# A change to a kernel

A Trainium2 kernel in Tile. Each change is traced through the code before it is run; then its result is given, and at the end why.

## The inputs

From the reference program:

~~~python
kernel_name = 'mk_xattn_ffn_d1_seqx_r4_11aa29'
~~~

The reference program's inputs, by name, type and shape:

~~~text
x: float32 [8, 512, 256]
ctx_2048: float32 [8, 512, 512]
mask_BxS2_fk1: float32 [8, 512]
L0_xattn_W_src: float32 [512, 512]
L0_xattn_b_src: float32 [512]
L0_xattn_W_tgt: float32 [256, 256]
L0_xattn_b_tgt: float32 [256]
L0_xattn_W_out: float32 [256, 512]
L0_xattn_b_out: float32 [256]
L0_ffn_gate_w: float32 [16, 256]
L0_ffn_w_gate: float32 [16, 256, 128]
L0_ffn_w_up: float32 [16, 256, 128]
L0_ffn_w_down: float32 [16, 128, 256]
L0_ffn_sw_gate: float32 [256, 128]
L0_ffn_sw_up: float32 [256, 128]
L0_ffn_sw_down: float32 [128, 256]
~~~

## The kernel

This version passes the check below.

~~~python
import math
from contextlib import ExitStack
import concourse.bass as bass
import concourse.tile as tile
from concourse import mybir
from concourse.masks import make_identity
from concourse._compat import with_exitstack
F32 = mybir.dt.float32
F32R = mybir.dt.float32r
F16 = mybir.dt.float16
BF16 = mybir.dt.bfloat16
I32 = mybir.dt.int32
AF = mybir.ActivationFunctionType
ALU = mybir.AluOpType
AX = mybir.AxisListType
PSUM = bass.MemoryType.PSUM
DRAM = bass.MemoryType.DRAM
@with_exitstack
def kernel_body(
    ctx: ExitStack,
    tc: tile.TileContext,
    x: bass.AP,
    cx: bass.AP,
    mask: bass.AP,
    W_src: bass.AP,
    b_src: bass.AP,
    W_tgt: bass.AP,
    b_tgt: bass.AP,
    W_out: bass.AP,
    b_out: bass.AP,
    gate_w: bass.AP,
    w_gate: bass.AP,
    w_up: bass.AP,
    w_down: bass.AP,
    sw_gate: bass.AP,
    sw_up: bass.AP,
    sw_down: bass.AP,
    out: bass.AP,
):
    nc = tc.nc
    P = 128
    B, S, D = x.shape
    CS = cx.shape[2]
    NH = 8
    HD = D // NH
    NT = S // P
    KC = CS // P
    E, _, H = w_gate.shape
    NE = E + 1
    TOPK = 8
    SCALE = 1.0 / math.sqrt(HD)
    LSH = 10.0 * math.log(2.0)
    NEG = -1.0e30
    EPS = 1e-5
    NSLOT = 8
    VW = 97
    WN = 1536
    FB = 1
    const = ctx.enter_context(tc.tile_pool(name="const", bufs=1))
    dram = ctx.enter_context(tc.tile_pool(name="dram", bufs=2, space=DRAM))
    small = ctx.enter_context(tc.tile_pool(name="small", bufs=2))
    ident = const.tile([P, P], F32, name="ident")
    make_identity(nc, ident)
    lsh = const.tile([P, 1], F32, name="lsh")
    nc.vector.memset(lsh, LSH)
    def rsqrt(dst, src, n, parts=P):
        half = small.tile([P, 8], F32, tag="rs_h", name="rs_h")[:parts, :n]
        tmp = small.tile([P, 8], F32, tag="rs_t", name="rs_t")[:parts, :n]
        itm = small.tile([P, 8], I32, tag="rs_i", name="rs_i")[:parts, :n]
        nc.vector.tensor_scalar(half, src, -0.5, None, ALU.mult)
        nc.vector.tensor_scalar(itm, src.bitcast(I32), 1, None, ALU.logical_shift_right)
        nc.vector.tensor_scalar(dst.bitcast(I32), itm, -1, 0x5F3759DF, ALU.mult, ALU.add)
        for _ in range(3):
            nc.vector.tensor_tensor(tmp, dst, dst, ALU.mult)
            nc.vector.tensor_tensor(tmp, tmp, half, ALU.mult)
            nc.vector.scalar_tensor_tensor(dst, tmp, 1.5, dst, ALU.add, ALU.mult)
    def ln_stats(xb):
        st = small.tile([P, NT, 6], F32, tag="ln_st", name="ln_st")
        mv = small.tile([P, NT, 2], F32, tag="ln_mv", name="ln_mv")
        ve = small.tile([P, NT], F32, tag="ln_ve", name="ln_ve")
        rs = small.tile([P, NT], F32, tag="ln_rs", name="ln_rs")
        for c in range(NT):
            nc.vector.bn_stats(st[:, c, :], xb[:, c, :])
            nc.vector.bn_aggr(mv[:, c, :], st[:, c, :])
        nc.vector.tensor_scalar(ve, mv[:, :, 1], EPS, None, ALU.add)
        rsqrt(rs, ve, NT)
        return mv, rs
    def split(hi, lo, src, hi_eng="act", lo_eng="dve"):
        if hi_eng == "act":
            nc.scalar.copy(hi, src)
        elif hi_eng == "dve":
            nc.vector.tensor_copy(hi, src)
        else:
            nc.gpsimd.tensor_scalar(hi, src, 1.0, None, ALU.mult)
        eng = nc.vector if lo_eng == "dve" else nc.gpsimd
        eng.tensor_tensor(lo, src, hi.bitcast(F32), ALU.subtract)
    def mm3(ps, lh, ll, rh, rl, start, stop):
        nc.tensor.matmul(ps, ll, rh, start=start, stop=False)
        nc.tensor.matmul(ps, lh, rl, start=False, stop=False)
        nc.tensor.matmul(ps, lh, rh, start=False, stop=stop)
    gwh = const.tile([P, 2, E], F32R, name="gwh")
    gwl = const.tile([P, 2, E], F32R, name="gwl")
    wpool = ctx.enter_context(tc.tile_pool(name="wpool", bufs=1))
    ap = ctx.enter_context(tc.tile_pool(name="ap", bufs=1))
    psS = ctx.enter_context(tc.tile_pool(name="psS", bufs=2, space=PSUM))
    pso = ctx.enter_context(tc.tile_pool(name="pso", bufs=1, space=PSUM))
    psm = ctx.enter_context(tc.tile_pool(name="psm", bufs=1, space=PSUM))
    psy = ctx.enter_context(tc.tile_pool(name="psy", bufs=1, space=PSUM))
    psg = ctx.enter_context(tc.tile_pool(name="psgu", bufs=1, space=PSUM))
    def misc(name):
        return psm.tile([P, 512], F32, tag="misc", name=name)
    def row(name, dt=F32, parts=P):
        return ap.tile([P, S], dt, tag="row", name=name, bufs=4)[:parts, :]
    def stage(name):
        return ap.tile([P, S], F32R, tag="stage", name=name, bufs=4)
    def n4(name):
        return ap.tile([P, NT, D], F32, tag="n4", name=name, bufs=2)
    xt = {}
    cxt = {}
    def load_x(b):
        xt[b] = ap.tile([P, NT, D], F32, tag="x", name=f"x{b}", bufs=3)
        nc.sync.dma_start(xt[b], x[b].rearrange("(c p) d -> p c d", p=P))
    def load_ctx(b):
        t = []
        for g in range(2):
            th = ap.tile([P, 2, CS], F32, tag="cx", name=f"cx{b}{g}", bufs=2)
            nc.sync.dma_start(th, cx[b, g * 256 : (g + 1) * 256, :].rearrange("(c p) f -> p c f", p=P))
            t += [th[:, 0, :], th[:, 1, :]]
        cxt[b] = t
    wsh = wpool.tile([P, KC, 2 * D], F32R, name="wsh")
    wsl = wpool.tile([P, KC, 2 * D], F32R, name="wsl")
    wth = wpool.tile([P, 2, D], F32R, name="wth")
    wtl = wpool.tile([P, 2, D], F32R, name="wtl")
    woh = wpool.tile([P, 4, D], F32R, name="woh")
    wol = wpool.tile([P, 4, D], F32R, name="wol")
    bkc = wpool.tile([P, 2], F32, name="bkc")
    bvc = wpool.tile([P, 2], F32, name="bvc")
    bqc = wpool.tile([P, 2], F32, name="bqc")
    bob = wpool.tile([P, D], F32, name="bob")
    mrow = dram.tile([B, S], F32, name="mrow", bufs=1)
    wdr = dram.tile([NE, P, WN], F32, name="wdr", bufs=1)
    load_x(0)
    load_ctx(0)
    wt_n = ap.tile([P, 2, D], F32, tag="x", name="wt_n", bufs=3)
    nc.sync.dma_start(wt_n, W_tgt.rearrange("(c p) f -> p c f", p=P))
    ws_n = []
    for g in range(2):
        t = n4(f"ws_n{g}").rearrange("p c d -> p (c d)").rearrange("p (c f) -> p c f", c=2)
        nc.sync.dma_start(t, W_src[g * 256 : (g + 1) * 256, :].rearrange("(c p) f -> p c f", p=P))
        ws_n += [t[:, 0, :], t[:, 1, :]]
    wo_n = ap.tile([P, 2, 2 * D], F32, tag="x", name="wo_n", bufs=3)
    nc.sync.dma_start(wo_n, W_out.rearrange("(c p) f -> p c f", p=P))
    with nc.allow_non_contiguous_dma("bias columns"):
        nc.sync.dma_start(bkc, b_src[0:D].rearrange("(c p) -> p c", p=P))
        nc.sync.dma_start(bvc, b_src[D : 2 * D].rearrange("(c p) -> p c", p=P))
        nc.sync.dma_start(bqc, b_tgt.rearrange("(c p) -> p c", p=P))
    nc.sync.dma_start(bob, b_out.unsqueeze(0).to_broadcast([P, D]))
    m8 = row("m8", parts=B)
    nc.sync.dma_start(m8, mask)
    nc.vector.tensor_scalar(m8, m8, 0.0, NEG, ALU.is_equal, ALU.mult)
    nc.sync.dma_start(mrow, m8)
    gw_n = row("gw_n", parts=E)[:, :D]
    nc.sync.dma_start(gw_n, gate_w)
    kst = [ap.tile([99, S], F32R, name=f"kst{i}") for i in range(NSLOT)]
    qst = [ap.tile([99, S], F32R, name=f"qst{i}") for i in range(NSLOT)]
    for i in range(NSLOT):
        nc.gpsimd.memset(kst[i][96:99, :].bitcast(F32), 1.0)
        nc.gpsimd.memset(qst[i][96:99, :].bitcast(F32), 1.0)
    v3s = [ap.tile([P, NT, NH, VW], BF16, name=f"v3_{i}") for i in range(2)]
    for i in range(2):
        nc.gpsimd.memset(v3s[i][:, :, :, HD : HD + 1], 1.0)
    def transposed(name, ins, n):
        ps = misc(name)
        for i, a in enumerate(ins):
            nc.tensor.transpose(ps[:, i * P : (i + 1) * P], a, ident)
        return ps[:, :n]
    for ic in range(2):
        ps = transposed(f"wtT{ic}", [wt_n[:, oc, ic * P : (ic + 1) * P] for oc in range(2)], D)
        split(wth[:, ic, :], wtl[:, ic, :], ps)
    for ic in range(KC):
        ps = transposed(f"wsT{ic}", [ws_n[oc][:, ic * P : (ic + 1) * P] for oc in range(4)], 2 * D)
        split(wsh[:, ic, :], wsl[:, ic, :], ps)
    for ic in range(4):
        ps = transposed(f"woT{ic}", [wo_n[:, oc, ic * P : (ic + 1) * P] for oc in range(2)], D)
        split(woh[:, ic, :], wol[:, ic, :], ps)
    onesf = row("onesf")[:, :P]
    nc.vector.memset(onesf, 1.0)
    bvf = row("bvf")[:, :D]
    bvh = stage("bvh")[:, :D]
    bvl = stage("bvl")[:, :D]
    for c in range(2):
        nc.vector.tensor_scalar(bvf[:, c * P : (c + 1) * P], onesf, bvc[:, c : c + 1], None, ALU.mult)
    split(bvh, bvl, bvf)
    psb = misc("psb")
    for c in range(2):
        mm3(psb[:, :D], bvh[:, c * P : (c + 1) * P], bvl[:, c * P : (c + 1) * P], woh[:, 2 + c, :], wol[:, 2 + c, :], c == 0, c == 1)
    nc.vector.tensor_tensor(bob, psb[:, :D], bob, ALU.add)
    gsq = row("gsq", parts=E)[:, :D]
    gss = small.tile([E, 1], F32, name="gss")
    grs = small.tile([E, 1], F32, name="grs")
    nc.vector.tensor_tensor(gsq, gw_n, gw_n, ALU.mult)
    nc.vector.tensor_reduce(gss, gsq, AX.X, ALU.add)
    nc.vector.tensor_scalar(gss, gss, 1e-24, None, ALU.max)
    rsqrt(grs, gss, 1, E)
    nc.vector.tensor_scalar(gw_n, gw_n, grs, None, ALU.mult)
    psgw = misc("psgw")
    for c in range(2):
        nc.tensor.transpose(psgw[:, c * E : (c + 1) * E], gw_n[:, c * P : (c + 1) * P], ident[:E, :E])
    split(gwh.rearrange("p c e -> p (c e)"), gwl.rearrange("p c e -> p (c e)"), psgw[:, : 2 * E])
    def prep_w(e):
        sg, su, sd = (w_gate[e], w_up[e], w_down[e]) if e < E else (sw_gate, sw_up, sw_down)
        raw = row(f"raw{e}")
        r4 = raw.rearrange("p (k j h) -> p k j h", k=2, j=2)
        rawd = row(f"rawd{e}")[:, :D]
        nc.sync.dma_start(r4[:, :, 0, :], sg.rearrange("(k p) h -> p k h", p=P))
        nc.sync.dma_start(r4[:, :, 1, :], su.rearrange("(k p) h -> p k h", p=P))
        nc.sync.dma_start(rawd, sd)
        w = wtile(f"wp{e}")
        split(w[:, 0:512], w[:, 512:1024], raw)
        split(w[:, 1024:1280], w[:, 1280:1536], rawd)
        nc.sync.dma_start(wdr[e], w.bitcast(F32))
    def wtile(name):
        return ap.tile([P, WN], F32R, tag="w", name=name, bufs=3)
    st = {}
    def prep_x(b):
        xb = xt[b]
        mv, rs = ln_stats(xb)
        xn = n4(f"xn{b}")
        for c in range(NT):
            nc.vector.tensor_scalar(xn[:, c, :], xb[:, c, :], mv[:, c, 0:1], rs[:, c : c + 1], ALU.subtract, ALU.mult)
        xh = ap.tile([P, 2, S], F32R, tag="xh", name=f"xh{b}")
        xl = ap.tile([P, 2, S], F32R, tag="xl", name=f"xl{b}")
        for k in range(2):
            ps = transposed(f"xT{b}{k}", [xn[:, c, k * P : (k + 1) * P] for c in range(NT)], S)
            split(xh[:, k, :], xl[:, k, :], ps)
        for c in range(NT):
            nc.gpsimd.tensor_tensor(xb[:, c, :], xb[:, c, :], bob, ALU.add)
        st[b] = {"xh": xh, "xl": xl}
    def prep_ctx(b):
        t = cxt[b]
        ch = ap.tile([P, KC, S], F32R, tag="ch", name=f"ch{b}")
        cl = ap.tile([P, KC, S], F32R, tag="cl", name=f"cl{b}")
        for c in range(NT):
            ps = transposed(f"cT{b}{c}", [t[c][:, k * P : (k + 1) * P] for k in range(KC)], S)
            p3 = ps.rearrange("p (k s) -> p k s", k=KC)
            split(ch[:, :, c * P : (c + 1) * P], cl[:, :, c * P : (c + 1) * P], p3)
        st[b]["ch"], st[b]["cl"] = ch, cl
    def slot(b, h):
        return (b * NH + h) % NSLOT
    def proj_q(b, m):
        s = st[b]
        mb = row(f"mb{b}{m}")
        nc.sync.dma_start(mb, mask[b : b + 1, :].to_broadcast([P, S]))
        ps = misc(f"q{b}{m}")
        for k in range(2):
            mm3(ps, wth[:, k, m * P : (m + 1) * P], wtl[:, k, m * P : (m + 1) * P], s["xh"][:, k, :], s["xl"][:, k, :], k == 0, k == 1)
        nc.vector.scalar_tensor_tensor(mb, ps, bqc[:, m : m + 1], mb, ALU.add, ALU.mult)
        qh = stage(f"qh{b}{m}")
        ql = stage(f"ql{b}{m}")
        split(qh, ql, mb, "act", "pool")
        for j in range(4):
            sl = slot(b, 4 * m + j)
            r = slice(j * HD, (j + 1) * HD)
            nc.sync.dma_start(qst[sl][0:32, :].bitcast(F32), qh[r, :].bitcast(F32))
            nc.sync.dma_start(qst[sl][32:64, :].bitcast(F32), qh[r, :].bitcast(F32))
            nc.sync.dma_start(qst[sl][64:96, :].bitcast(F32), ql[r, :].bitcast(F32))
    def proj_k(b, m):
        s = st[b]
        ps = misc(f"k{b}{m}")
        for k in range(KC):
            mm3(ps, wsh[:, k, m * P : (m + 1) * P], wsl[:, k, m * P : (m + 1) * P], s["ch"][:, k, :], s["cl"][:, k, :], k == 0, k == KC - 1)
        kh = stage(f"kh{b}{m}")
        kl = stage(f"kl{b}{m}")
        nc.scalar.activation(kh, ps, AF.Identity, bias=bkc[:, m : m + 1])
        nc.vector.scalar_tensor_tensor(kl, ps, bkc[:, m : m + 1], kh.bitcast(F32), ALU.add, ALU.subtract)
        for j in range(4):
            sl = slot(b, 4 * m + j)
            r = slice(j * HD, (j + 1) * HD)
            nc.sync.dma_start(kst[sl][0:32, :].bitcast(F32), kh[r, :].bitcast(F32))
            nc.sync.dma_start(kst[sl][32:64, :].bitcast(F32), kl[r, :].bitcast(F32))
            nc.sync.dma_start(kst[sl][64:96, :].bitcast(F32), kh[r, :].bitcast(F32))
            nc.sync.dma_start(kst[sl][96:97, :].bitcast(F32), mrow[b : b + 1, :])
    def proj_v(b, g):
        s = st[b]
        ps = misc(f"v{b}{g}")
        for i in range(2):
            c = 2 * g + i
            for k in range(KC):
                mm3(ps[:, i * D : (i + 1) * D], s["ch"][:, k, c * P : (c + 1) * P], s["cl"][:, k, c * P : (c + 1) * P], wsh[:, k, D : 2 * D], wsl[:, k, D : 2 * D], k == 0, k == KC - 1)
        v3 = v3s[b % 2]
        pv = ps.rearrange("p (i h d) -> p i h d", i=2, h=NH)
        cs = slice(2 * g, 2 * g + 2)
        b1 = v3[:, cs, :, 0:HD]
        b2 = v3[:, cs, :, HD + 1 : 2 * HD + 1]
        b3 = v3[:, cs, :, 2 * HD + 1 : 3 * HD + 1]
        r1 = row(f"vr{b}{g}").rearrange("p (i h d) -> p i h d", i=2, h=NH)
        nc.scalar.copy(b1, pv)
        nc.vector.tensor_tensor(r1, pv, b1, ALU.subtract)
        nc.vector.tensor_copy(b2, r1)
        nc.gpsimd.tensor_tensor(b3, r1, b2, ALU.subtract)
    def out_proj(b, nm, lh, ll, wk):
        xb = xt[b]
        for g in range(2):
            ps = misc(f"{nm}{b}{g}")
            for i in range(2):
                c = 2 * g + i
                for k in range(2):
                    mm3(ps[:, i * D : (i + 1) * D], lh[k][:, c * P : (c + 1) * P], ll[k][:, c * P : (c + 1) * P], woh[:, wk + k, :], wol[:, wk + k, :], k == 0, k == 1)
            xg = xb[:, 2 * g : 2 * g + 2, :].rearrange("p c d -> p (c d)")
            nc.vector.tensor_tensor(xg, ps, xg, ALU.add)
    def xpart(b):
        s = st[b]
        out_proj(b, "xo", [s["xh"][:, k, :] for k in range(2)], [s["xl"][:, k, :] for k in range(2)], 0)
    def scores_max(b, h):
        sl = slot(b, h)
        if h % 4 == 0:
            st[b][f"nm{h // 4}"] = small.tile([P, NT, 4], F32, tag="nm", name=f"nm{b}{h}")
        nm = st[b][f"nm{h // 4}"]
        for c in range(NT):
            ps = psS.tile([P, S], F32, tag="s", name=f"s1_{b}{h}{c}")
            nc.tensor.matmul(ps, qst[sl][0:97, c * P : (c + 1) * P], kst[sl][0:97, :], start=True, stop=True)
            nc.vector.tensor_reduce(nm[:, c, h % 4 : h % 4 + 1], ps, AX.X, ALU.max, negate=True)
    def max_rows(b, g):
        nm = st[b][f"nm{g}"]
        mx = small.tile([P, NT, 4, 2], F32R, tag="mx", name=f"mx{b}{g}")
        nc.vector.tensor_copy(mx[:, :, :, 0], nm)
        nc.vector.tensor_tensor(mx[:, :, :, 1], nm, mx[:, :, :, 0].bitcast(F32), ALU.subtract)
        ps = misc(f"mT{b}{g}")
        for c in range(NT):
            nc.tensor.transpose(ps[:8, c * P : (c + 1) * P], mx[:, c].rearrange("p h j -> p (h j)").bitcast(F32), ident)
        mt = row(f"mt{b}{g}", F32, 8)
        nc.scalar.copy(mt.bitcast(F32R), ps[:8, :])
        for j in range(4):
            nc.sync.dma_start(qst[slot(b, 4 * g + j)][97:99, :].bitcast(F32), mt[2 * j : 2 * j + 2, :])
    def probs(b, h):
        sl = slot(b, h)
        P4 = []
        for c in range(NT):
            ps = psS.tile([P, S], F32, tag="s", name=f"s2_{b}{h}{c}")
            nc.tensor.matmul(ps, kst[sl][0:99, c * P : (c + 1) * P], qst[sl][0:99, :], start=True, stop=True)
            p32 = row(f"p32_{b}{h}{c}")
            ph = ap.tile([P, S], F16, tag="ph", name=f"ph_{b}{h}{c}", bufs=6)
            pl = ap.tile([P, S], F16, tag="pl", name=f"pl_{b}{h}{c}", bufs=6)
            nc.scalar.activation(p32, ps, AF.Exp, bias=lsh, scale=SCALE)
            nc.scalar.activation(ph, ps, AF.Exp, bias=lsh, scale=SCALE)
            nc.gpsimd.tensor_tensor(pl, p32, ph, ALU.subtract)
            P4.append((ph, pl))
        return P4
    def attend(b, h, P4):
        s = st[b]
        v3 = v3s[b % 2]
        if h == 0:
            s["on"] = n4(f"on{b}")
        on = s["on"]
        po = pso.tile([P, NT, P], F32, tag="o", name=f"o{b}{h}")
        for k, (ph, pl) in enumerate(P4):
            for c in range(NT):
                nc.tensor.matmul(po[:, c, 0:VW], ph[:, c * P : (c + 1) * P], v3[:, k, h, :], start=(k == 0 and c == 0), stop=False, skip_group_check=True)
                nc.tensor.matmul(po[:, c, 0 : 2 * HD + 1], pl[:, c * P : (c + 1) * P], v3[:, k, h, 0 : 2 * HD + 1], start=False, stop=(k == NT - 1), skip_group_check=True)
        oc = ap.tile([P, NT, VW], F32, tag="oc", name=f"oc{b}{h}", bufs=2)
        nc.scalar.copy(oc, po[:, :, 0:VW])
        r = small.tile([P, NT, 1], F32, tag="orc", name=f"orc{b}{h}")
        nc.vector.reciprocal(r, oc[:, :, HD : HD + 1])
        t = ap.tile([P, NT, HD], F32, tag="ot", name=f"ot{b}{h}", bufs=2)
        nc.vector.tensor_tensor(t, oc[:, :, HD + 1 : 2 * HD + 1], oc[:, :, 2 * HD + 1 : VW], ALU.add)
        nc.vector.tensor_tensor(t, t, oc[:, :, 0:HD], ALU.add)
        nc.vector.tensor_tensor(on[:, :, h * HD : (h + 1) * HD], t, r.to_broadcast([P, NT, HD]), ALU.mult)
    def finish(b):
        on = st[b]["on"]
        oh, ol = [], []
        for k in range(2):
            ps = transposed(f"oT{b}{k}", [on[:, c, k * P : (k + 1) * P] for c in range(NT)], S)
            oh.append(stage(f"oh{b}{k}"))
            ol.append(stage(f"ol{b}{k}"))
            split(oh[k], ol[k], ps)
        out_proj(b, "oo", oh, ol, 2)
    fs = {}
    def ffn_prep(b):
        xb = xt[b]
        mv, rs = ln_stats(xb)
        xf = n4(f"xf{b}")
        for c in range(NT):
            nc.vector.tensor_scalar(xf[:, c, :], xb[:, c, :], mv[:, c, 0:1], rs[:, c : c + 1], ALU.subtract, ALU.mult)
        fh = ap.tile([P, 2, S], F32R, tag="fh", name=f"fh{b}", bufs=FB)
        fl = ap.tile([P, 2, S], F32R, tag="fl", name=f"fl{b}", bufs=FB)
        for k in range(2):
            ps = transposed(f"fT{b}{k}", [xf[:, c, k * P : (k + 1) * P] for c in range(NT)], S)
            split(fh[:, k, :], fl[:, k, :], ps)
        ss = small.tile([P, NT], F32, tag="ss", name=f"ss{b}")
        rn = small.tile([P, NT], F32, tag="rn", name=f"rn{b}")
        nc.vector.tensor_tensor(ss, rs, rs, ALU.mult)
        nc.vector.scalar_tensor_tensor(ss, ss, float(D), mv[:, :, 1], ALU.mult, ALU.mult)
        nc.vector.tensor_scalar(ss, ss, 1e-24, None, ALU.max)
        rsqrt(rn, ss, NT)
        lg = misc(f"lg{b}")[:, : NT * E].rearrange("p (c e) -> p c e", c=NT)
        for c in range(NT):
            for k in range(2):
                mm3(lg[:, c, :], fh[:, k, c * P : (c + 1) * P], fl[:, k, c * P : (c + 1) * P], gwh[:, k, :], gwl[:, k, :], k == 0, k == 1)
        sc = small.tile([P, NT, E], F32, tag="sc", name=f"sc{b}")
        nc.vector.tensor_tensor(sc, lg, rn.unsqueeze(2).to_broadcast([P, NT, E]), ALU.mult)
        nc.scalar.activation(sc, sc, AF.Tanh, scale=0.5)
        nc.vector.tensor_scalar(sc, sc, 0.5, 0.5, ALU.mult, ALU.add)
        t8 = small.tile([P, NT, TOPK], F32, tag="t8", name=f"t8{b}")
        rep = small.tile([P, NT, E], F32, tag="rep", name=f"rep{b}")
        for c in range(NT):
            nc.vector.max(t8[:, c, :], sc[:, c, :])
            nc.vector.match_replace(rep[:, c, :], t8[:, c, :], sc[:, c, :], 0.0)
        sm = small.tile([P, NT], F32, tag="sm", name=f"sm{b}")
        nc.vector.tensor_reduce(sm, t8, AX.X, ALU.add)
        nc.vector.tensor_scalar(sm, sm, 2.0, None, ALU.mult)
        nc.vector.reciprocal(sm, sm)
        nc.vector.tensor_tensor(sc, sc, rep, ALU.subtract)
        nc.vector.tensor_tensor(sc, sc, sm.unsqueeze(2).to_broadcast([P, NT, E]), ALU.mult)
        pc = misc(f"gT{b}")
        for c in range(NT):
            nc.tensor.transpose(pc[:E, c * P : (c + 1) * P], sc[:, c, :], ident)
        ct = row(f"ct{b}", parts=E)
        nc.scalar.copy(ct, pc[:E, :])
        cd = dram.tile([E, S], F32, tag="cd", name=f"cd{b}")
        nc.sync.dma_start(cd, ct)
        fs[b] = [fh, fl, cd, None, None]
    def up(b, e):
        fh, fl, cd = fs[b][:3]
        w = wtile(f"w{b}_{e}")
        nc.sync.dma_start(w.bitcast(F32), wdr[e])
        if e < E:
            cb = ap.tile([P, S], F32, tag="cb", name=f"cb{b}_{e}", bufs=3)
            nc.sync.dma_start(cb, cd[e : e + 1, :].to_broadcast([P, S]))
        g = psg.tile([P, S], F32, tag="g", name=f"g{b}_{e}")
        u = psg.tile([P, S], F32, tag="u", name=f"u{b}_{e}")
        for j, ps in ((0, g), (1, u)):
            for k in range(2):
                o = (2 * k + j) * H
                mm3(ps, w[:, o : o + H], w[:, 512 + o : 512 + o + H], fh[:, k, :], fl[:, k, :], k == 0, k == 1)
        a = ap.tile([P, S], F32, tag="act", name=f"act{b}_{e}", bufs=3)
        nc.scalar.activation(a, g, AF.Tanh, scale=0.5)
        nc.vector.scalar_tensor_tensor(a, a, 1.0, g, ALU.add, ALU.mult)
        if e < E:
            nc.gpsimd.tensor_tensor(a, a, cb, ALU.mult)
            nc.vector.tensor_tensor(a, u, a, ALU.mult)
        else:
            nc.vector.scalar_tensor_tensor(a, a, 0.5, u, ALU.mult, ALU.mult)
        hh = ap.tile([P, S], F32R, tag="hh", name=f"hh{b}_{e}", bufs=2)
        hl = ap.tile([P, S], F32R, tag="hl", name=f"hl{b}_{e}", bufs=2)
        split(hh, hl, a, "act", "dve")
        return w, hh, hl
    def down(b, e, w, hh, hl):
        y = fs[b][3]
        for c in range(NT):
            cs = slice(c * P, (c + 1) * P)
            o = y[:, c, :]
            nc.tensor.matmul(o, hl[:, cs], w[:, 1024:1280], start=(e == 0 and c % 2 == 0), stop=False, skip_group_check=True)
            nc.tensor.matmul(o, hh[:, cs], w[:, 1280:1536], start=False, stop=False, skip_group_check=True)
            nc.tensor.matmul(o, hh[:, cs], w[:, 1024:1280], start=False, stop=(e == NE - 1), skip_group_check=True)
    def expert(b, e):
        f = fs[b]
        if e == 0:
            f[3] = psy.tile([P, NT, D], F32, tag="y", name=f"y{b}")
        cur = (b, e, *up(b, e))
        if f[4] is not None:
            down(*f[4])
        f[4] = cur
        if e == NE - 1:
            down(*cur)
            xb = xt[b]
            for c in range(0, NT, 2):
                nc.vector.tensor_tensor(xb[:, c : c + 2, :], f[3][:, c : c + 2, :], xb[:, c : c + 2, :], ALU.add)
            nc.sync.dma_start(out[b].rearrange("(c p) d -> p c d", p=P), xb)
    units = [(b, e) for b in range(B) for e in range(NE)]
    done = [0]
    def experts(n, last):
        for _ in range(n):
            if done[0] < len(units) and units[done[0]][0] <= last:
                expert(*units[done[0]])
                done[0] += 1
    prep_x(0)
    prep_ctx(0)
    proj_q(0, 0)
    proj_k(0, 0)
    proj_v(0, 0)
    proj_v(0, 1)
    load_x(1)
    load_ctx(1)
    xpart(0)
    for h in range(4):
        scores_max(0, h)
    max_rows(0, 0)
    pend = None
    we = 0
    for b in range(B):
        nb = b + 1 < B
        for h in range(NH):
            if h == 0:
                proj_q(b, 1)
                proj_k(b, 1)
            cur = (b, h, probs(b, h))
            if pend is not None:
                attend(*pend)
            pend = cur
            if h == 0:
                if b > 0:
                    finish(b - 1)
                    if b > 1:
                        experts(NE, b - 2)
                    ffn_prep(b - 1)
            elif h == 1:
                scores_max(b, 4)
                scores_max(b, 5)
            elif h == 2:
                scores_max(b, 6)
                scores_max(b, 7)
                max_rows(b, 1)
            if nb:
                if h == 2:
                    st[b + 1] = {}
                    prep_x(b + 1)
                elif h == 3:
                    prep_ctx(b + 1)
                    if b + 2 < B:
                        load_x(b + 2)
                        load_ctx(b + 2)
                elif h == 4:
                    proj_q(b + 1, 0)
                    proj_k(b + 1, 0)
                elif h == 5:
                    proj_v(b + 1, 0)
                    scores_max(b + 1, 0)
                    scores_max(b + 1, 1)
                elif h == 6:
                    scores_max(b + 1, 2)
                    scores_max(b + 1, 3)
                    max_rows(b + 1, 0)
                    proj_v(b + 1, 1)
                elif h == 7:
                    xpart(b + 1)
            if b == 0:
                for _ in range(3 if h == 0 else 2):
                    if we < NE:
                        prep_w(we)
                        we += 1
            else:
                experts(3 if h == 1 else 2, b - 1)
    attend(*pend)
    finish(B - 1)
    experts(NE, B - 2)
    ffn_prep(B - 1)
    experts(NE, B - 1)
_INS = ['x', 'ctx_2048', 'mask_BxS2_fk1', 'L0_xattn_W_src', 'L0_xattn_b_src', 'L0_xattn_W_tgt', 'L0_xattn_b_tgt', 'L0_xattn_W_out', 'L0_xattn_b_out', 'L0_ffn_gate_w', 'L0_ffn_w_gate', 'L0_ffn_w_up', 'L0_ffn_w_down', 'L0_ffn_sw_gate', 'L0_ffn_sw_up', 'L0_ffn_sw_down']
_OUTS = [((8, 512, 256), 'float32')]
def kernel(**inputs):
    import numpy as _np
    import concourse.bacc as _bacc
    import concourse.tile as _tile
    from concourse import mybir as _mybir
    from concourse.bass_utils import run_bass_kernel_spmd as _run
    nc = _bacc.Bacc("TRN2", target_bir_lowering=False, num_devices=1)
    arrays, args = {}, []
    for name in _INS:
        a = _np.ascontiguousarray(inputs[name])
        if a.dtype.kind in "iu":
            a = a.astype(_np.int64)
        arrays[f"in_{name}_dram"] = a
        args.append(nc.dram_tensor(f"in_{name}_dram", a.shape, _mybir.dt.from_np(a.dtype), kind="ExternalInput").ap())
    for i, (shape, dtype) in enumerate(_OUTS):
        dt = _mybir.dt.from_np(_np.dtype(dtype))
        args.append(nc.dram_tensor(f"out_{i}_dram", shape, dt, kind="ExternalOutput").ap())
    with _tile.TileContext(nc) as tc:
        kernel_body(tc, *args)
    r = _run(nc, [arrays], core_ids=[0])
    got = tuple(r.results[0][f"out_{i}_dram"] for i in range(len(_OUTS)))
    return got[0]
~~~

## The check

Each version is built for the chip and then run in the instruction-level simulator with its race detector on. The run must end, and the outputs must be finite and agree with the reference within bounds. A version can fail by a data race, a semaphore race, a deadlock, NaN or inf, wrong values, a read of memory that it has not written, or a refusal by the build. The simulator fills memory that was never written with NaN and refuses most reads of bytes that still belong to an earlier tile. Tile gives a tile its slot at its first write; tiles of one tag take their slots in the order in which the code first writes them, while other ready work may be reordered; a deadlock over slots is found when the kernel is built. The race detector takes semaphore waits and drains, with what follows from them, as order. Queue order serves between TensorE's matmuls and transposes, except in the row-tile case below; on another engine it does not order a compute instruction's write after an earlier compute instruction's read, whatever the distance. It also counts as data races, when nothing orders them, two engines on one PSUM bank and 32-partition quadrant, reads included; two matmuls from different row tiles of one tiling mode into one bank and quadrant; and two Pool instructions in which different Q7 cores both read or both write the same 16 partitions, the cores being counted from each operand's start partition. A wait on an engine's compute instruction covers its earlier compute instructions. Most reads of SBUF or PSUM bytes last written under another tensor's name are refused, padding included.

## Change 1, to the kernel above

~~~diff
--- before.py
+++ after.py
@@ -52,10 +52,9 @@
     LSH = 10.0 * math.log(2.0)
     NEG = -1.0e30
     EPS = 1e-5
-    NSLOT = 8
     VW = 97
     WN = 1536
-    FB = 1
+    FB = 2
     const = ctx.enter_context(tc.tile_pool(name="const", bufs=1))
     dram = ctx.enter_context(tc.tile_pool(name="dram", bufs=2, space=DRAM))
     small = ctx.enter_context(tc.tile_pool(name="small", bufs=2))
@@ -102,15 +101,13 @@
     gwl = const.tile([P, 2, E], F32R, name="gwl")
     wpool = ctx.enter_context(tc.tile_pool(name="wpool", bufs=1))
     ap = ctx.enter_context(tc.tile_pool(name="ap", bufs=1))
-    psS = ctx.enter_context(tc.tile_pool(name="psS", bufs=2, space=PSUM))
-    pso = ctx.enter_context(tc.tile_pool(name="pso", bufs=1, space=PSUM))
-    psm = ctx.enter_context(tc.tile_pool(name="psm", bufs=1, space=PSUM))
+    psm = ctx.enter_context(tc.tile_pool(name="psm", bufs=4, space=PSUM))
     psy = ctx.enter_context(tc.tile_pool(name="psy", bufs=1, space=PSUM))
     psg = ctx.enter_context(tc.tile_pool(name="psgu", bufs=1, space=PSUM))
     def misc(name):
         return psm.tile([P, 512], F32, tag="misc", name=name)
     def row(name, dt=F32, parts=P):
-        return ap.tile([P, S], dt, tag="row", name=name, bufs=4)[:parts, :]
+        return ap.tile([P, S], dt, tag="row", name=name, bufs=2)[:parts, :]
     def stage(name):
         return ap.tile([P, S], F32R, tag="stage", name=name, bufs=4)
     def n4(name):
@@ -122,10 +119,10 @@
         nc.sync.dma_start(xt[b], x[b].rearrange("(c p) d -> p c d", p=P))
     def load_ctx(b):
         t = []
-        for g in range(2):
-            th = ap.tile([P, 2, CS], F32, tag="cx", name=f"cx{b}{g}", bufs=2)
-            nc.sync.dma_start(th, cx[b, g * 256 : (g + 1) * 256, :].rearrange("(c p) f -> p c f", p=P))
-            t += [th[:, 0, :], th[:, 1, :]]
+        for c in range(NT):
+            th = ap.tile([P, CS], F32, tag="cx", name=f"cx{b}{c}", bufs=2)
+            nc.sync.dma_start(th, cx[b, c * P : (c + 1) * P, :])
+            t.append(th)
         cxt[b] = t
     wsh = wpool.tile([P, KC, 2 * D], F32R, name="wsh")
     wsl = wpool.tile([P, KC, 2 * D], F32R, name="wsl")
@@ -137,7 +134,8 @@
     bvc = wpool.tile([P, 2], F32, name="bvc")
     bqc = wpool.tile([P, 2], F32, name="bqc")
     bob = wpool.tile([P, D], F32, name="bob")
-    mrow = dram.tile([B, S], F32, name="mrow", bufs=1)
+    kscr = dram.tile([2 * B, 67, 4, S], F32, name="kscr", bufs=1)
+    qscr = dram.tile([2 * B, 65, 4, S], F32, name="qscr", bufs=1)
     wdr = dram.tile([NE, P, WN], F32, name="wdr", bufs=1)
     load_x(0)
     load_ctx(0)
@@ -158,17 +156,16 @@
     m8 = row("m8", parts=B)
     nc.sync.dma_start(m8, mask)
     nc.vector.tensor_scalar(m8, m8, 0.0, NEG, ALU.is_equal, ALU.mult)
-    nc.sync.dma_start(mrow, m8)
+    o16 = row("o16", parts=16)
+    nc.gpsimd.memset(o16, 1.0)
+    for g in range(2):
+        nc.sync.dma_start(kscr[:, 64].rearrange("(b g) j s -> b g j s", g=2)[:, g], m8.unsqueeze(1).to_broadcast([B, 4, S]))
+    nc.sync.dma_start(kscr[:, 65:67].rearrange("n r j s -> n (r j) s"), o16.unsqueeze(1).to_broadcast([16, 8, S]))
+    nc.sync.dma_start(qscr[:, 64], o16.unsqueeze(1).to_broadcast([16, 4, S]))
     gw_n = row("gw_n", parts=E)[:, :D]
     nc.sync.dma_start(gw_n, gate_w)
-    kst = [ap.tile([99, S], F32R, name=f"kst{i}") for i in range(NSLOT)]
-    qst = [ap.tile([99, S], F32R, name=f"qst{i}") for i in range(NSLOT)]
-    for i in range(NSLOT):
-        nc.gpsimd.memset(kst[i][96:99, :].bitcast(F32), 1.0)
-        nc.gpsimd.memset(qst[i][96:99, :].bitcast(F32), 1.0)
-    v3s = [ap.tile([P, NT, NH, VW], BF16, name=f"v3_{i}") for i in range(2)]
-    for i in range(2):
-        nc.gpsimd.memset(v3s[i][:, :, :, HD : HD + 1], 1.0)
+    v3 = ap.tile([P, NT, NH, VW], BF16, name="v3")
+    nc.gpsimd.memset(v3[:, :, :, HD : HD + 1], 1.0)
     def transposed(name, ins, n):
         ps = misc(name)
         for i, a in enumerate(ins):
@@ -245,8 +242,9 @@
             p3 = ps.rearrange("p (k s) -> p k s", k=KC)
             split(ch[:, :, c * P : (c + 1) * P], cl[:, :, c * P : (c + 1) * P], p3)
         st[b]["ch"], st[b]["cl"] = ch, cl
-    def slot(b, h):
-        return (b * NH + h) % NSLOT
+    def stack(b, h):
+        q, k = st[b][f"stk{h // 4}"]
+        return q[:, h % 4, :], k[:, h % 4, :]
     def proj_q(b, m):
         s = st[b]
         mb = row(f"mb{b}{m}")
@@ -258,12 +256,13 @@
         qh = stage(f"qh{b}{m}")
         ql = stage(f"ql{b}{m}")
         split(qh, ql, mb, "act", "pool")
-        for j in range(4):
-            sl = slot(b, 4 * m + j)
-            r = slice(j * HD, (j + 1) * HD)
-            nc.sync.dma_start(qst[sl][0:32, :].bitcast(F32), qh[r, :].bitcast(F32))
-            nc.sync.dma_start(qst[sl][32:64, :].bitcast(F32), qh[r, :].bitcast(F32))
-            nc.sync.dma_start(qst[sl][64:96, :].bitcast(F32), ql[r, :].bitcast(F32))
+        n = 2 * b + m
+        nc.sync.dma_start(qscr[n, 0:32].rearrange("r j s -> j r s"), qh.bitcast(F32))
+        nc.sync.dma_start(qscr[n, 32:64].rearrange("r j s -> j r s"), ql.bitcast(F32))
+        t = ap.tile([99, 4, S], F32R, tag="qst", name=f"qst{b}{m}", bufs=2)
+        nc.sync.dma_start(t[0:32].bitcast(F32), qscr[n, 0:32])
+        nc.sync.dma_start(t[32:97].bitcast(F32), qscr[n])
+        s[f"q{m}"] = t
     def proj_k(b, m):
         s = st[b]
         ps = misc(f"k{b}{m}")
@@ -273,13 +272,13 @@
         kl = stage(f"kl{b}{m}")
         nc.scalar.activation(kh, ps, AF.Identity, bias=bkc[:, m : m + 1])
         nc.vector.scalar_tensor_tensor(kl, ps, bkc[:, m : m + 1], kh.bitcast(F32), ALU.add, ALU.subtract)
-        for j in range(4):
-            sl = slot(b, 4 * m + j)
-            r = slice(j * HD, (j + 1) * HD)
-            nc.sync.dma_start(kst[sl][0:32, :].bitcast(F32), kh[r, :].bitcast(F32))
-            nc.sync.dma_start(kst[sl][32:64, :].bitcast(F32), kl[r, :].bitcast(F32))
-            nc.sync.dma_start(kst[sl][64:96, :].bitcast(F32), kh[r, :].bitcast(F32))
-            nc.sync.dma_start(kst[sl][96:97, :].bitcast(F32), mrow[b : b + 1, :])
+        n = 2 * b + m
+        nc.sync.dma_start(kscr[n, 32:64].rearrange("r j s -> j r s"), kh.bitcast(F32))
+        nc.sync.dma_start(kscr[n, 0:32].rearrange("r j s -> j r s"), kl.bitcast(F32))
+        t = ap.tile([99, 4, S], F32R, tag="kst", name=f"kst{b}{m}", bufs=2)
+        nc.sync.dma_start(t[0:32].bitcast(F32), kscr[n, 32:64])
+        nc.sync.dma_start(t[32:99].bitcast(F32), kscr[n])
+        s[f"stk{m}"] = (s[f"q{m}"], t)
     def proj_v(b, g):
         s = st[b]
         ps = misc(f"v{b}{g}")
@@ -287,7 +286,6 @@
             c = 2 * g + i
             for k in range(KC):
                 mm3(ps[:, i * D : (i + 1) * D], s["ch"][:, k, c * P : (c + 1) * P], s["cl"][:, k, c * P : (c + 1) * P], wsh[:, k, D : 2 * D], wsl[:, k, D : 2 * D], k == 0, k == KC - 1)
-        v3 = v3s[b % 2]
         pv = ps.rearrange("p (i h d) -> p i h d", i=2, h=NH)
         cs = slice(2 * g, 2 * g + 2)
         b1 = v3[:, cs, :, 0:HD]
@@ -312,33 +310,34 @@
         s = st[b]
         out_proj(b, "xo", [s["xh"][:, k, :] for k in range(2)], [s["xl"][:, k, :] for k in range(2)], 0)
     def scores_max(b, h):
-        sl = slot(b, h)
+        qs, ks = stack(b, h)
         if h % 4 == 0:
             st[b][f"nm{h // 4}"] = small.tile([P, NT, 4], F32, tag="nm", name=f"nm{b}{h}")
         nm = st[b][f"nm{h // 4}"]
         for c in range(NT):
-            ps = psS.tile([P, S], F32, tag="s", name=f"s1_{b}{h}{c}")
-            nc.tensor.matmul(ps, qst[sl][0:97, c * P : (c + 1) * P], kst[sl][0:97, :], start=True, stop=True)
+            ps = psm.tile([P, S], F32, tag="misc", name=f"s1_{b}{h}{c}")
+            nc.tensor.matmul(ps, qs[0:97, c * P : (c + 1) * P], ks[0:97, :], start=True, stop=True)
             nc.vector.tensor_reduce(nm[:, c, h % 4 : h % 4 + 1], ps, AX.X, ALU.max, negate=True)
     def max_rows(b, g):
         nm = st[b][f"nm{g}"]
-        mx = small.tile([P, NT, 4, 2], F32R, tag="mx", name=f"mx{b}{g}")
-        nc.vector.tensor_copy(mx[:, :, :, 0], nm)
-        nc.vector.tensor_tensor(mx[:, :, :, 1], nm, mx[:, :, :, 0].bitcast(F32), ALU.subtract)
+        mx = small.tile([P, NT, 2, 4], F32R, tag="mx", name=f"mx{b}{g}")
+        nc.vector.tensor_copy(mx[:, :, 0, :], nm)
+        nc.vector.tensor_tensor(mx[:, :, 1, :], nm, mx[:, :, 0, :].bitcast(F32), ALU.subtract)
         ps = misc(f"mT{b}{g}")
         for c in range(NT):
-            nc.tensor.transpose(ps[:8, c * P : (c + 1) * P], mx[:, c].rearrange("p h j -> p (h j)").bitcast(F32), ident)
+            nc.tensor.transpose(ps[:8, c * P : (c + 1) * P], mx[:, c].rearrange("p j h -> p (j h)").bitcast(F32), ident)
         mt = row(f"mt{b}{g}", F32, 8)
         nc.scalar.copy(mt.bitcast(F32R), ps[:8, :])
-        for j in range(4):
-            nc.sync.dma_start(qst[slot(b, 4 * g + j)][97:99, :].bitcast(F32), mt[2 * j : 2 * j + 2, :])
+        ms = dram.tile([2, 4, S], F32, tag="ms", name=f"ms{b}{g}")
+        nc.sync.dma_start(ms.rearrange("j h s -> (j h) s"), mt)
+        nc.sync.dma_start(st[b][f"stk{g}"][0][97:99].bitcast(F32), ms)
     def probs(b, h):
-        sl = slot(b, h)
+        qs, ks = stack(b, h)
         P4 = []
         for c in range(NT):
-            ps = psS.tile([P, S], F32, tag="s", name=f"s2_{b}{h}{c}")
-            nc.tensor.matmul(ps, kst[sl][0:99, c * P : (c + 1) * P], qst[sl][0:99, :], start=True, stop=True)
-            p32 = row(f"p32_{b}{h}{c}")
+            ps = psm.tile([P, S], F32, tag="misc", name=f"s2_{b}{h}{c}")
+            nc.tensor.matmul(ps, ks[0:99, c * P : (c + 1) * P], qs[0:99, :], start=True, stop=True)
+            p32 = ap.tile([P, S], F32, tag="p32", name=f"p32_{b}{h}{c}", bufs=3)
             ph = ap.tile([P, S], F16, tag="ph", name=f"ph_{b}{h}{c}", bufs=6)
             pl = ap.tile([P, S], F16, tag="pl", name=f"pl_{b}{h}{c}", bufs=6)
             nc.scalar.activation(p32, ps, AF.Exp, bias=lsh, scale=SCALE)
@@ -348,11 +347,10 @@
         return P4
     def attend(b, h, P4):
         s = st[b]
-        v3 = v3s[b % 2]
         if h == 0:
             s["on"] = n4(f"on{b}")
         on = s["on"]
-        po = pso.tile([P, NT, P], F32, tag="o", name=f"o{b}{h}")
+        po = psm.tile([P, NT, P], F32, tag="misc", name=f"o{b}{h}")
         for k, (ph, pl) in enumerate(P4):
             for c in range(NT):
                 nc.tensor.matmul(po[:, c, 0:VW], ph[:, c * P : (c + 1) * P], v3[:, k, h, :], start=(k == 0 and c == 0), stop=False, skip_group_check=True)
@@ -392,10 +390,14 @@
         nc.vector.scalar_tensor_tensor(ss, ss, float(D), mv[:, :, 1], ALU.mult, ALU.mult)
         nc.vector.tensor_scalar(ss, ss, 1e-24, None, ALU.max)
         rsqrt(rn, ss, NT)
+        lt = misc(f"lt{b}")
+        for k in range(2):
+            mm3(lt[:E, :], gwh[:, k, :], gwl[:, k, :], fh[:, k, :], fl[:, k, :], k == 0, k == 1)
+        ls = row(f"ls{b}", parts=E)
+        nc.scalar.copy(ls, lt[:E, :])
         lg = misc(f"lg{b}")[:, : NT * E].rearrange("p (c e) -> p c e", c=NT)
         for c in range(NT):
-            for k in range(2):
-                mm3(lg[:, c, :], fh[:, k, c * P : (c + 1) * P], fl[:, k, c * P : (c + 1) * P], gwh[:, k, :], gwl[:, k, :], k == 0, k == 1)
+            nc.tensor.transpose(lg[:, c, :], ls[:, c * P : (c + 1) * P], ident[:E, :E])
         sc = small.tile([P, NT, E], F32, tag="sc", name=f"sc{b}")
         nc.vector.tensor_tensor(sc, lg, rn.unsqueeze(2).to_broadcast([P, NT, E]), ALU.mult)
         nc.scalar.activation(sc, sc, AF.Tanh, scale=0.5)
@@ -432,7 +434,7 @@
             for k in range(2):
                 o = (2 * k + j) * H
                 mm3(ps, w[:, o : o + H], w[:, 512 + o : 512 + o + H], fh[:, k, :], fl[:, k, :], k == 0, k == 1)
-        a = ap.tile([P, S], F32, tag="act", name=f"act{b}_{e}", bufs=3)
+        a = ap.tile([P, S], F32, tag="act", name=f"act{b}_{e}", bufs=2)
         nc.scalar.activation(a, g, AF.Tanh, scale=0.5)
         nc.vector.scalar_tensor_tensor(a, a, 1.0, g, ALU.add, ALU.mult)
         if e < E:
@@ -477,9 +479,6 @@
     prep_ctx(0)
     proj_q(0, 0)
     proj_k(0, 0)
-    proj_v(0, 0)
-    proj_v(0, 1)
-    load_x(1)
     load_ctx(1)
     xpart(0)
     for h in range(4):
@@ -490,18 +489,18 @@
     for b in range(B):
         nb = b + 1 < B
         for h in range(NH):
-            if h == 0:
-                proj_q(b, 1)
-                proj_k(b, 1)
             cur = (b, h, probs(b, h))
             if pend is not None:
                 attend(*pend)
             pend = cur
             if h == 0:
+                proj_v(b, 0)
+                proj_v(b, 1)
+                proj_q(b, 1)
+                proj_k(b, 1)
+            if h == 0:
                 if b > 0:
                     finish(b - 1)
-                    if b > 1:
-                        experts(NE, b - 2)
                     ffn_prep(b - 1)
             elif h == 1:
                 scores_max(b, 4)
@@ -517,20 +516,17 @@
                 elif h == 3:
                     prep_ctx(b + 1)
                     if b + 2 < B:
-                        load_x(b + 2)
                         load_ctx(b + 2)
                 elif h == 4:
                     proj_q(b + 1, 0)
                     proj_k(b + 1, 0)
                 elif h == 5:
-                    proj_v(b + 1, 0)
                     scores_max(b + 1, 0)
                     scores_max(b + 1, 1)
                 elif h == 6:
                     scores_max(b + 1, 2)
                     scores_max(b + 1, 3)
                     max_rows(b + 1, 0)
-                    proj_v(b + 1, 1)
                 elif h == 7:
                     xpart(b + 1)
             if b == 0:
@@ -539,7 +535,9 @@
                         prep_w(we)
                         we += 1
             else:
-                experts(3 if h == 1 else 2, b - 1)
+                experts(3 if h == 1 else 2, b - 1 if h > 0 else b - 2)
+            if h == 0 and nb:
+                load_x(b + 1)
     attend(*pend)
     finish(B - 1)
     experts(NE, B - 2)
~~~

### Trace

1. Hunks in order.
- `NSLOT` removed; `FB` 1 to 2 (tags fh, fl).
- `psS`, `pso` removed; `psm` bufs 4; tag row bufs 4 to 2.
- `load_ctx`: four [128, CS] tiles, tag cx, bufs 2.
- `mrow` replaced by DRAM `kscr` [16,67,4,512] and `qscr` [16,65,4,512].
- New row tile `o16`; DMAs fill `kscr` rows 64..66 and `qscr` row 64; one `v3`.
- `stack` replaces `slot`; `proj_q`, `proj_k` go through DRAM into tags qst, kst ([99,4,S], bufs 2).
- Scores, probs and `po` move to tag misc; `mx` reordered; new `ms`; `p32` gets its own tag, bufs 3.
- Router logits via `lt`, `ls` and transposes; act bufs 3 to 2.
- Schedule: `proj_v`, `proj_q(b,1)`, `proj_k(b,1)` after `attend` at h==0; `load_x` moved; expert draining changed.

2. PSUM: misc 4 banks, `y` [P,4,256] fp32 2 banks, g and u 1 each: 8 of 8. `po` is 512 fp32, one bank. Each misc tile is read out before the code asks for four more. It fits.

3. Tag row with two slots, in code order of first writes: m8, o16, gw_n, onesf, bvf, gsq. Can each get a slot?
- m8 takes slot A and is released after the two `kscr[:, 64]` DMAs. o16 takes B and is released after its two DMAs.
- gw_n (`dma_start(gw_n, gate_w)`) takes a slot, say A. Its readers are `tensor_tensor(gsq, gw_n, gw_n)`, the in-place scale and the `psgw` transposes, so it holds A until after gsq is written.
- onesf (`memset(onesf, 1.0)`) takes B.
- bvf is first written by `tensor_scalar(bvf[:, c*P:(c+1)*P], onesf, bvc[:, c:c+1], None, ALU.mult)`. This reads onesf, so onesf and bvf are live together, and c=1 reads onesf again.
- bvf therefore needs slot A. A is freed only when gw_n's accessors finish, the first being the write of gsq. gsq has tag row, needs a slot itself, and comes after bvf in first-write order.
- Could gw_n be delayed instead? The code writes gw_n before onesf and bvf, and tiles of one tag are first written in code order, so gw_n owns its slot first.
- Live set at bvf's write: gw_n, onesf, bvf, three tiles against `bufs=2`. With bufs 4 in the passing version the set gw_n, onesf, bvf, gsq fit.
The cycle is bvf waits for gw_n's release, which waits for gsq, which waits behind bvf; onesf's release also waits for bvf. This slot deadlock holds on every schedule and is found at build.

4. Is there an earlier refusal while tracing the new DMAs?
- `kscr[:, 64]` is [16,4,512]; split (b g) and index g gives [8,4,512]; source `m8` broadcast [8,4,512]. Shapes agree, and the Trainium skill, DMA: Bandwidth & Descriptors, allows a repeating source while each destination element is named once.
- `kscr[:, 65:67]` as n (r j) s: r stride 2048, j stride 512 times 4, mergeable, [16,8,512]; matches o16's broadcast.
- `qscr[n, 0:32].rearrange("r j s -> j r s")` is [4,32,512] against `qh` [128,512]: equal element counts, partition j*32+r maps to (j,r), last dim contiguous, and the permutation is on the DRAM side. The lines of `dma_start` that check shape rank are not printed.
- All DMAs are F32 to F32 through `bitcast`, so no cast on the sync queue.
No printed line forces a refusal here.

5. SBUF per partition in KiB. ap pool: row 4, stage 8, n4 8, x 12, cx 4 (CS=512), qst 16, kst 16, v3 6208 B, w 18, xh+xl 8, ch+cl 16, p32 6, ph+pl 12, oc about 3, ot 1, fh+fl 16, cb 6, act 4, hh+hl 8: about 172. The passing version had row 8, cx 8, 16 stacks 32, two v3 12, fh+fl 8, act 6, no p32: changes are -4, -4, 0, -6, +8, -2, +6, net -2. `ls` uses tag row. Space shrinks.

6. Stack contents. q tile: rows 0:32 qh, rows 32:97 from `qscr[n]` give qh, ql, ones at 96; rows 97:99 from `ms`. k tile: rows 0:32 kh, 32:99 give kl, kh, mask at 96, ones at 97, 98. This matches the old layout. `scores_max` reads 0:97 only, and `probs` reads 0:99 after `max_rows`. `mx` order (j h) gives mt rows j*4+h, and `ms` [2,4,S] lands as partition 97+j, head h. Correct. Slots: qst(0,0), (0,1), then (1,0) at h==4 reuses the slot whose last reader is `probs(0,3)`; (1,1) at b=1,h=0 follows `probs(0,7)`. Two slots suffice.

7. Single `v3`: at h==0, `attend(b-1,7)` is traced before `proj_v(b,0)`, and `attend(b,0)` runs at h==1 after both halves. `ch`, `cl` of b stay until `prep_ctx(b+1)` at h==3. Values are right.

8. Tag cx: `load_ctx(1)` in the prologue issues four tiles on two slots; tiles 2 and 3 wait until `prep_ctx(1)` at h==3 reads tiles 0 and 1. That reader depends on nothing behind those DMAs provided the scheduler reorders other ready work, which it may. No certain cycle.

9. Experts and tag x. With NE=17: b=1 runs 3+2*6=15 units of batch 0; b=2,h=0 runs the last 2 with `last = b-2`, then `load_x(3)` takes x0's slot after the store. `ffn_prep(1)` precedes these, and FB=2 keeps fh(0) alive. After the last trip, the rest of batch B-2 drains with `experts(NE, B-2)`. In the prologue x0, wt_n, wo_n fill three slots, released before `load_x(1)`. Consistent.

10. Router: `lt[:E]` is gw transposed times f, [16,512], one accumulation group starting at k==0; transposes write disjoint columns of `lg`. `ls` is released before `ct`. In `prep_w`, raw and rawd fit two row slots. Fine.

11. Weighing. Steps 2 and 5 to 10 show no certain fault. Step 3 shows three row tiles live at once on two slots in the prologue, independent of schedule, met at build before any simulation. The only rival is a tracing refusal of a new DMA shape, which nothing printed establishes. The forecast is a slot deadlock found by the build.

Verdict before the run: it deadlocks (chance of passing: 3 in 100).

### Result

The version deadlocked.

~~~text
DeadlockException: Deadlock detected!
Tile cx02_106 (needed by I-107, InstDMACopy from kernel.py::124) is waiting for a slot of tag 'cx' of pool 'ap' (bufs=2); all of that tag's slots are held by cx00_102, cx01_104.
Tile bvf_195 (needed by I-198, InstTensorScalarPtr from kernel.py::189) is waiting for a slot of tag 'row' of pool 'ap' (bufs=2); all of that tag's slots are held by gw_n_131, onesf_193.
Tile x3_3703 (needed by I-3704, InstDMACopy from kernel.py::119) is waiting for a slot of tag 'x' of pool 'ap' (bufs=3); all of that tag's slots are held by x0_100, x1_625, x2_1909.
If the tiles on a line above must be live at the same time, raise bufs= for their tag or give some of them another tag.
  line 565, in kernel: with _tile.TileContext(nc) as tc:
~~~

## Trying a fix

Step 3 found it: bvf_195 waits on tag row (bufs=2), held by gw_n_131 and onesf_193. The cx02_106 line follows, since cT00 comes after psb in tag misc; x3_3703 waits for stalled batch 0. Moving bvf to idle tag p32 breaks the cycle without extra space.

~~~diff
--- before.py
+++ after.py
@@ -183,5 +183,5 @@
     onesf = row("onesf")[:, :P]
     nc.vector.memset(onesf, 1.0)
-    bvf = row("bvf")[:, :D]
+    bvf = ap.tile([P, S], F32, tag="p32", name="bvf", bufs=3)[:, :D]
     bvh = stage("bvh")[:, :D]
     bvl = stage("bvl")[:, :D]
~~~

onesf is now released once bvf is written, so gsq takes its row slot beside gw_n. bvf leaves p32 before the first probs, and the tag's size stays [P, S] F32, so space is unchanged. Later, ph and pl with 6 slots hold s2 tiles 2 and 3, yet po still finds a misc bank. The unrun DRAM round trips remain the main risk, and their row layout agrees. Chance of passing: 82 in 100.

The patched version passed the check.

The run confirms that moving `bvf` alone to `p32` ends the build deadlock, with the `cx` and `x` waits, and that the DRAM round trips give right values in the simulator; the patched version was not run on a chip. The patch cures the fault for the check. It gives up no part of the change; `row` keeps `bufs=2`. Moving `onesf` instead would likely also break the cycle, but no run tested that.

## Why change 1 failed

The deciding rule is Tile's: a tile takes its slot at its first write, in code order within a tag, and keeps it until its last accessor has finished. Any accessor, the last or an earlier one, may itself write a later tile of the same tag, so lowering `bufs` can close a cycle that no reordering opens. Before the change, four `row` slots covered this stretch of the prologue.

On a chip. The build stops while the instructions are being ordered, so no program exists and nothing reaches a chip.

The trace in hindsight. Step 3 decided it and holds. One sentence of step 9 is false as written: of `x0`, `wt_n` and `wo_n`, only the last two are released before `load_x(1)`. `x0` keeps its slot until the store to `out[0]`, and the message shows it held beside `x1` and `x2`. Step 4 left open the lines of `dma_start` that are not printed; the patched version keeps those DMAs and passed, so that doubt is settled. Step 8 rested on the scheduler reordering ready work; the patched version keeps `load_ctx` unchanged and passed, so `cx` has no cycle of its own. Step 10's claim that `raw` and `rawd` fit two `row` slots is borne out too, since the patched version leaves both in tag `row`.

To carry over. When a change lowers `bufs` for a shared tag, list that tag's tiles in first-write order, prologue included, and count the live ones at each write. A tile of which any reader, not only the last, writes a later tile of the same tag keeps its slot at least until that write is done.
